# A change to a kernel

A Trainium2 kernel in Tile for eight cores. Each change is traced through the code before it is run; then its result is given, and at the end why.

## The inputs

From the reference program:

~~~python
kernel_name = 'mk_xattn_ffn_d1_seqx_r4_38bf6c'
~~~

The reference program's inputs, by name, type and shape, before any split over the cores:

~~~text
x: bfloat16 [4, 1024, 256]
ctx_1024: bfloat16 [4, 154, 256]
L0_xattn_Wq: bfloat16 [256, 256]
L0_xattn_Wk: bfloat16 [256, 256]
L0_xattn_Wv: bfloat16 [256, 256]
L0_xattn_Wp: bfloat16 [256, 256]
L0_xattn_bp: bfloat16 [256]
L0_xattn_ln_g: bfloat16 [16]
L0_xattn_ln_b: bfloat16 [16]
L0_ffn_W_gate_router: bfloat16 [256, 8]
L0_ffn_expert_bias: bfloat16 [8]
L0_ffn_Wg: bfloat16 [8, 256, 192]
L0_ffn_Wu: bfloat16 [8, 256, 192]
L0_ffn_Wd: bfloat16 [8, 192, 256]
L0_ffn_Wg_s: bfloat16 [256, 192]
L0_ffn_Wu_s: bfloat16 [256, 192]
L0_ffn_Wd_s: bfloat16 [192, 256]
~~~

## The kernel

This version passes the check below.

~~~python
import contextlib
import numpy as np
from concourse import mybir
import concourse.bass as bass
F16 = mybir.dt.float16
BF = mybir.dt.bfloat16
F32 = mybir.dt.float32
I32 = mybir.dt.int32
A = mybir.ActivationFunctionType
OP = mybir.AluOpType
AX = mybir.AxisListType
NK = 154
NR = NK - 128
H = 256
GU = 768
WE = GU + 512
def input_shard_spec():
    return {
        "x": (("core_a", "core_b"), "hbm", None),
        "ctx_1024": (("core_a", "core_b"), None, None),
    }
def _constants():
    c = {}
    eye = np.eye(128)
    blk = np.kron(np.eye(8), np.ones((16, 16))) / 16.0
    p = np.arange(128)
    c["ident"] = eye
    c["center"] = eye - blk
    c["quad"] = (p[:, None] // 32 == np.arange(4)[None, :]).astype(np.float64)
    c["par"] = ((p[:, None] // 16) % 2 == np.arange(2)[None, :]).astype(np.float64)
    c["one"] = (p[:, None] % 32 == 16 - 16 * np.arange(2)[None, :]).astype(np.float64)
    c["desc"] = np.tile(8.0 - np.arange(8), (128, 1))
    c["blk"] = blk
    c["ones"] = np.ones((128, 128))
    onesm = np.zeros((128, 2, 32))
    onesr = np.zeros((128, 2, 128))
    for q in range(2):
        onesm[:, q, 16 * q : 16 * q + 16] = 1
        for j in range(4):
            onesr[32 * j : 32 * j + NR, q, 32 * j + 16 * q : 32 * j + 16 * q + 16] = 1
    c["onesm"] = onesm.reshape(128, 64)
    c["onesr"] = onesr.reshape(128, 256)
    off, parts, o = {}, [], 0
    for k, v in c.items():
        off[k] = (o, v.shape[1])
        o += v.shape[1]
        parts.append(v)
    return np.concatenate(parts, 1).astype(np.float16), off
def kernel(tc, ins, outs):
    nc = tc.nc
    ctab, coff = _constants()
    cdram = nc.inline_tensor(ctab, name="ctab")
    x_d = ins["x"][0]
    ctx_d = ins["ctx_1024"][0]
    g = lambda n: ins["L0_" + n]
    PE, ACT, DVE, POOL = nc.tensor, nc.scalar, nc.vector, nc.gpsimd
    E = mybir.EngineType
    with contextlib.ExitStack() as held:
        sb = held.enter_context(tc.sbuf_pool(name="sb", bufs=1))
        ps = held.enter_context(tc.psum_pool(name="ps", bufs=1))
        T = lambda shape, dt, name: sb.tile(shape, dt, name=name)
        R = lambda shape, dt, name, bufs=2: sb.tile(shape, dt, name=name, tag=name, bufs=bufs)
        big = [ps.tile([128, 2, 512], F32, name=f"big{i}") for i in range(2)]
        one = [ps.tile([128, 512], F32, name=f"one{i}") for i in range(4)]
        turns = {"big": 0, "m": 0}
        banks = lambda i: (big[i][:, 0, :], big[i][:, 1, :]) if i < 2 else (one[2][:], one[3][:])
        def nextbig():
            turns["big"] += 1
            return big[turns["big"] % 2]
        def nextm():
            turns["m"] += 1
            return one[2 + turns["m"] % 2]
        w3 = lambda t, n: t[:].rearrange("p (a b) -> p a b", b=n)
        cst = T([128, ctab.shape[1]], F16, "cst")
        def C(name, lo=0, hi=None):
            o, w = coff[name]
            return cst[:, o + lo : o + (w if hi is None else hi)]
        x = T([128, 4, 256], BF, "x")
        cx = T([77, 2, 256], BF, "cx")
        wq = T([128, 2, 256], BF, "wq")
        wk = T([128, 2, 256], BF, "wk")
        wv = T([128, 2, 256], BF, "wv")
        wp = T([128, 2, 256], BF, "wp")
        gb = T([128, 2], BF, "gb")
        gr = T([1, 32], BF, "gr")
        bp = T([1, 256], BF, "bp")
        wr = T([128, 2, 8], BF, "wr")
        eb = T([128, 8], BF, "eb")
        we = T([128, 9, WE], BF, "we")
        wgu = we[:, :, 0:GU].rearrange("p e (c f) -> p e c f", c=2)
        wd = we[:, :, GU:WE].rearrange("p e (c f) -> p e c f", c=2)
        w2 = lambda n: g(n)[:].rearrange("(c p) d -> p c d", p=128)
        ks = lambda w: w.rearrange("(c p) f -> p c f", p=128)
        s1 = coff["blk"][0]
        xd = x_d.rearrange("(h p t) d -> p h t d", h=2, t=2)
        nc.sync.dma_start(out=cst[:, :s1], in_=cdram[:, :s1])
        nc.scalar.dma_start(out=wq[:], in_=w2("xattn_Wq"))
        nc.gpsimd.dma_start(out=cx[:], in_=ctx_d[:, :].rearrange("(p k) d -> p k d", k=2))
        nc.sync.dma_start(out=x[:, 0:2, :], in_=xd[:, 0])
        nc.scalar.dma_start(out=wk[:], in_=w2("xattn_Wk"))
        nc.sync.dma_start(out=x[:, 2:4, :], in_=xd[:, 1])
        nc.sync.dma_start(out=gr[:, 0:16], in_=g("xattn_ln_g")[:].unsqueeze(0))
        nc.sync.dma_start(out=gr[:, 16:32], in_=g("xattn_ln_b")[:].unsqueeze(0))
        ACT.preload_act_table_set("natural_log_exp_and_others")
        with nc.allow_non_contiguous_dma(reason="16 layer-norm scales, one per partition"):
            nc.gpsimd.dma_start(
                out=gb[:, 0:1], in_=g("xattn_ln_g")[:].unsqueeze(0).unsqueeze(2).broadcast_to([8, 16, 1])
            )
            nc.gpsimd.dma_start(
                out=gb[:, 1:2], in_=g("xattn_ln_b")[:].unsqueeze(0).unsqueeze(2).broadcast_to([8, 16, 1])
            )
        nc.sync.dma_start(out=cst[:, s1:], in_=cdram[:, s1:])
        nc.sync.dma_start(out=wv[:], in_=w2("xattn_Wv"))
        nc.sync.dma_start(out=wp[:], in_=w2("xattn_Wp"))
        nc.sync.dma_start(out=bp[:], in_=g("xattn_bp")[:].unsqueeze(0))
        nc.sync.dma_start(out=wr[:], in_=ks(g("ffn_W_gate_router")[:]))
        nc.sync.dma_start(out=eb[:], in_=g("ffn_expert_bias")[:].partition_broadcast(128))
        nc.sync.dma_start(out=wgu[:, 8, :, 0:192], in_=ks(g("ffn_Wg_s")[:]))
        nc.sync.dma_start(out=wgu[:, 8, :, 192:256], in_=ks(g("ffn_Wu_s")[:, 128:192]))
        nc.sync.dma_start(out=wgu[:, 8, :, 256:384], in_=ks(g("ffn_Wu_s")[:, 0:128]))
        nc.sync.dma_start(out=wd[:, 8, 0, :], in_=g("ffn_Wd_s")[0:128, :])
        nc.sync.dma_start(out=wd[0:64, 8, 1, :], in_=g("ffn_Wd_s")[128:192, :])
        for e in range(8):
            nc.sync.dma_start(out=wgu[:, e, :, 0:192], in_=ks(g("ffn_Wg")[e]))
            nc.sync.dma_start(out=wgu[:, e, :, 192:256], in_=ks(g("ffn_Wu")[e][:, 128:192]))
            nc.sync.dma_start(out=wgu[:, e, :, 256:384], in_=ks(g("ffn_Wu")[e][:, 0:128]))
        nc.sync.dma_start(out=wd[:, 0:8, 0, :], in_=g("ffn_Wd")[:, 0:128, :].rearrange("e p d -> p e d"))
        nc.sync.dma_start(out=wd[0:64, 0:8, 1, :], in_=g("ffn_Wd")[:, 128:192, :].rearrange("e p d -> p e d"))
        warm = T([128, 512], F16, "warm")
        DVE.memset(warm[:], 0.0)
        def keep_warm(n, bank=None):
            for _ in range(n):
                PE.matmul(bank or big[0][:, 1, :], warm[:, 0:128], warm[:], start=True, stop=True)
        keep_warm(5)
        eps = T([128, 1], F32, "eps")
        DVE.memset(eps[:], 1e-5)
        mhalf = T([128, 2], F32, "mhalf")
        DVE.memset(mhalf[:], -0.5)
        ctxT = T([128, 2, 160], BF, "ctxT")
        krem = T([128, 2, 2, 4, 32], F16, "krem")
        vm = T([128, 2, 8, 2, 16], F16, "vm")
        vr = T([128, 2, 2, 4, 2, 16], F16, "vr")
        h1s, h0s, sgs = (
            [[T([128, w], F16, f"{n}_{h}{i}") for i in range(3)] for h in range(2)]
            for n, w in (("h1", H), ("h0", H), ("sg", 512))
        )
        yss = [T([128, 256], F32, f"ys_{i}") for i in range(2)]
        for t in (ctxT, krem, vm, vr, *h1s[0], *h1s[1]):
            DVE.memset(t[:], 0.0)
        ident, center, quad, desc = C("ident"), C("center"), C("quad"), C("desc")
        msk = T([128, 2, 2], F32, "msk_par")
        gq = T([128, 2, 2], F32, "gq")
        bk = T([128, 2], F32, "bk")
        ebf = T([128, 8], F32, "ebf")
        def turn(src, mat, name, copy, dt=F16):
            dst = T([128, 2, 256], dt, name)
            pt = w3(nextm(), 256)
            for cc in range(2):
                for oc in range(2):
                    PE.matmul(
                        pt[:, cc, oc * 128 : oc * 128 + 128], src[:, oc, cc * 128 : cc * 128 + 128], mat,
                        start=True, stop=True,
                    )
            copy(dst[:], pt)
            return dst
        stx = T([128, 4, 6], F32, "stx")
        mvx = T([128, 4, 2], F32, "mvx")
        evx = T([128, 4, 1], BF, "evx")
        xT = T([128, 2, 2, H], F16, "xT")
        px = big[1][:].rearrange("p h (c t) -> p h c t", c=2)
        qh = [T([128, 2, 2, H], F16, f"qh{h}") for h in range(2)]
        qn = [T([128, 2, H], F16, f"qn{h}") for h in range(2)]
        ql = [T([128, 2, H], F32, f"ql{h}") for h in range(2)]
        qr = [T([128, 2, H], F32, f"qr{h}") for h in range(2)]
        qsq = [T([128, 2, H], BF, f"qsq{h}") for h in range(2)]
        xc = T([128, 4, 256], F16, "xc")
        def turn_x(h):
            for t in range(2):
                for cc in range(2):
                    PE.matmul(
                        big[1][:, h, cc * H + t * 128 : cc * H + t * 128 + 128],
                        xc[:, 2 * h + t, cc * 128 : cc * 128 + 128], ident, start=True, stop=True,
                    )
        def xstats(h):
            ts, hs = (2 * h, 2 * h + 1), slice(2 * h, 2 * h + 2)
            for t in ts:
                DVE.bn_stats(stx[:, t, :], x[:, t, :])
            for t in ts:
                DVE.bn_aggr(mvx[:, t, :], stx[:, t, :])
            for t in ts:
                DVE.tensor_scalar(xc[:, t, :], x[:, t, :], mvx[:, t, 0:1], None, OP.subtract)
            POOL.tensor_scalar(evx[:, hs], mvx[:, hs, 1:2], 1e-5, 1e-5, OP.add, OP.mult)
        def q_matmul(h, pq):
            for oc in range(2):
                for cc in range(2):
                    PE.matmul(
                        pq[:, oc, :], wqT[:, cc, oc * 128 : oc * 128 + 128], xT[:, h, cc, :],
                        start=(cc == 0), stop=(cc == 1),
                    )
        def q_eps(h, pqv):
            for t in range(2):
                PE.matmul(
                    pqv[:, :, t * 128 : t * 128 + 128], evx[:, 2 * h + t, :].broadcast_to([128, 128]),
                    ident.unsqueeze(1).broadcast_to([128, 2, 128]), start=(t == 0), stop=False, skip_group_check=True,
                )
        def q_var(h, pqv):
            PE.matmul(pqv, C("blk"), qsq[h][:], start=False, stop=True, skip_group_check=True)
        def q_scale(h, c, pq):
            DVE.tensor_tensor(qn[h][:, c], pq[:, c], qr[h][:, c], OP.mult)
            for par in range(2):
                (DVE, POOL)[par].tensor_scalar(
                    qh[h][:, par, c], qn[h][:, c], gq[:, 0, par : par + 1], gq[:, 1, par : par + 1], OP.mult, OP.add
                )
        gsq = T([1, 32], F32, "gsq")
        lim = T([1, 4], F32, "lim")
        unsafe = T([1, 1], I32, "unsafe")
        ksq = T([128, 2, 160], BF, "ksq")
        kl = T([128, 2, 160], F32, "kl")
        kr = T([128, 2, 160], F32, "kr")
        kn = T([128, 2, 160], F16, "kn")
        kp = T([128, 2, 2, 160], F16, "kp")
        half = lambda t: w3(t, H)
        pq0, pqv0, pq1, pqv1 = half(one[0]), half(one[1]), half(one[3]), half(one[1])
        pk = one[2][:, 0:320].rearrange("p (a b) -> p a b", b=160)
        pkv = one[3][:, 0:320].rearrange("p (a b) -> p a b", b=160)
        ptc = one[1][:, 0:308].rearrange("p (c k m) -> p c k m", c=2, k=2)
        wvT = T([128, 2, 256], BF, "wvT")
        wpT = T([128, 2, 256], BF, "wpT")
        ctxR = T([128, 2, 4, 32], BF, "ctxR")
        pv, pvr = one[2][:, 0:256], one[2][:, 256:512]
        def turn_w(src, dst, bank, copy):
            pt = w3(bank, 256)
            for cc in range(2):
                for oc in range(2):
                    PE.matmul(
                        pt[:, cc, oc * 128 : oc * 128 + 128], src[:, oc, cc * 128 : cc * 128 + 128], ident,
                        start=True, stop=True,
                    )
            copy(dst[:], pt)
        held.enter_context(tc.manual_schedule(engines={E.PE, E.Activation, E.DVE, E.Pool}))
        POOL.tensor_copy(msk[:, 0, :], C("par"))
        POOL.tensor_copy(msk[:, 1, :], C("one"))
        for i in range(2):
            POOL.tensor_tensor(gq[:, i, :], msk[:, 0, :], gb[:, i : i + 1].broadcast_to([128, 2]), OP.mult)
        turns["m"] = 0
        wqT = turn(wq, center, "wqT", ACT.copy)
        keep_warm(1)
        wkT = turn(wk, center, "wkT", ACT.copy)
        xstats(0)
        for cc in range(2):
            for kc in range(2):
                PE.matmul(
                    ptc[:, cc, kc, :], cx[:, kc, cc * 128 : cc * 128 + 128], ident[0:77, 0:77],
                    start=True, stop=True,
                )
        DVE.tensor_copy(ctxT[:, :, 0:NK], ptc.rearrange("p c k m -> p c (k m)"))
        POOL.tensor_copy(ctxR[:], ctxT[:, :, 128:160].unsqueeze(2).broadcast_to([128, 2, 4, 32]))
        turn_x(0)
        ACT.copy(xT[:, 0], px[:, 0])
        for oc in range(2):
            for cc in range(2):
                PE.matmul(
                    pk[:, oc, :], wkT[:, cc, oc * 128 : oc * 128 + 128], ctxT[:, cc, :],
                    start=(cc == 0), stop=(cc == 1),
                )
        ACT.activation(ksq[:], pk, A.Square)
        keep_warm(1)
        xstats(1)
        q_matmul(0, pq0)
        ACT.activation(qsq[0][:], pq0, A.Square)
        turn_x(1)
        PE.matmul(pkv, C("blk"), ksq[:], start=True, stop=True)
        ACT.activation(kl[:], pkv, A.Ln, bias=eps[:])
        q_eps(0, pqv0)
        q_var(0, pqv0)
        ACT.activation(kr[:], kl[:], A.Exp, scale=-0.5)
        ACT.activation(ql[0][:], pqv0, A.Ln)
        ACT.activation(qr[0][:], ql[0][:], A.Exp, scale=-0.5)
        DVE.tensor_tensor(gsq[:], gr[:], gr[:], OP.mult)
        POOL.tensor_tensor(bk[:], gq[:, 1, :], msk[:, 1, :], OP.add)
        DVE.tensor_copy(xT[:, 1], px[:, 1])
        DVE.tensor_reduce(lim[:, 0:1], gsq[:, 0:16], AX.X, OP.max)
        DVE.tensor_reduce(lim[:, 1:2], gsq[:, 16:32], AX.X, OP.add)
        POOL.tensor_scalar(lim[:, 2:3], lim[:, 0:1], 16.0, lim[:, 1:2], OP.mult, OP.add)
        POOL.tensor_scalar(lim[:, 3:4], lim[:, 2:3], 75.0, None, OP.is_le)
        POOL.tensor_scalar(unsafe[:], lim[:, 3:4], -1.0, 1.0, OP.mult, OP.add)
        DVE.tensor_tensor(kn[:], pk, kr[:], OP.mult)
        for par in range(2):
            (DVE, POOL)[par].tensor_scalar(
                kp[:, par], kn[:], gq[:, 0, par : par + 1], bk[:, par : par + 1], OP.mult, OP.add
            )
        q_matmul(1, pq1)
        q_eps(1, pqv1)
        ACT.activation(qsq[1][:], pq1, A.Square)
        turn_w(wv, wvT, big[0][:, 0, :], ACT.copy)
        q_var(1, pqv1)
        for cc in range(2):
            PE.matmul(pv, ctxT[:, cc, 0:128], wvT[:, cc, :], start=(cc == 0), stop=(cc == 1))
        for cc in range(2):
            PE.matmul(pvr, ctxR[:, cc], wvT[:, cc, :], start=(cc == 0), stop=(cc == 1), skip_group_check=True)
        q_scale(0, 0, pq0)
        flag = nc.values_load(
            unsafe[0:1, 0:1], engines=[E.PE, E.DVE], min_val=0, max_val=1,
            skip_runtime_bounds_check_because="a comparison's result",
        )
        def keys_rest(c):
            for par in range(2):
                POOL.tensor_tensor(
                    krem[:, par, c, :, 0:NR],
                    kp[:, par, c, 128:NK].unsqueeze(1).broadcast_to([128, 4, NR]),
                    quad.unsqueeze(2).broadcast_to([128, 4, NR]),
                    OP.mult,
                )
        mneg = T([128, 4, 2, 16], F16, "mneg")
        mx = T([128, 4], F32, "mx")
        def shift(h, cs):
            with tc.If(flag > 0):
                for t in range(2):
                    for c in cs:
                        for par in range(2):
                            DVE.memset(mneg[:], 0.0)
                            for jj in range(2):
                                s = big[1][:, 1, :]
                                for u in range(2):
                                    r = slice(64 * jj + 32 * u, 64 * jj + 32 * u + 32)
                                    PE.matmul(
                                        s[:, u * H : u * H + NK], qh[h][r, par, c, t * 128 : t * 128 + 128],
                                        kp[r, par, c, 0:NK], start=True, stop=True,
                                    )
                                DVE.tensor_reduce(
                                    mx[:, 2 * jj : 2 * jj + 2], s.rearrange("p (a b) -> p a b", b=H)[:, :, 0:NK], AX.X, OP.max
                                )
                            DVE.tensor_scalar(mneg[:, :, 1 - par, 0], mx[:], -1.0, None, OP.mult)
                            PE.matmul(big[1][:, 1, 0:128], mneg[:], ident, start=True, stop=True)
                            qs = qh[h][:, par, c, t * 128 : t * 128 + 128]
                            DVE.tensor_tensor(qs, big[1][:, 1, 0:128], qs, OP.add)
        x2 = T([128, 4, 256], F32, "x2")
        hT = T([128, 2, 2, H], F16, "hT")
        po, psm = [one[c][:, 0:H] for c in range(2)], [one[c][:, H : 2 * H] for c in range(2)]
        rs = [T([128, 2, H], F32, f"rs{h}") for h in range(2)]
        oT = [T([128, 2, H], F16, f"oT{h}") for h in range(2)]
        def scores(h, c, jj):
            s = one[2] if jj == 2 else nextbig()
            if jj == 2:
                p = R([128, 1, 2 * H], BF, "pr_", 3)
                for par in range(2):
                    PE.matmul(
                        s[:, par * H : par * H + H], krem[:, par, c], qh[h][:, par, c, :], start=True, stop=True
                    )
                ACT.activation(p[:, 0, :], s[:], A.Exp, scale=0.5)
            else:
                p = R([128, 2, 2 * H], BF, "p", 6)
                for par in range(2):
                    for u in range(2):
                        j = 2 * jj + u
                        r = slice(32 * j, 32 * j + 32)
                        PE.matmul(
                            s[:, u, par * H : par * H + H], kp[r, par, c, 0:128], qh[h][r, par, c, :],
                            start=True, stop=True,
                        )
                ACT.activation(p[:], s[:], A.Exp, scale=0.5)
            return p
        def values(c, pa, pb):
            for dst, w in ((psm, "onesm"), (po, None)):
                for par in range(2):
                    for j in range(4):
                        r = slice(32 * j, 32 * j + 32)
                        lw = vm[:, par, 4 * c + j] if w is None else C("onesm", 32 * par, 32 * par + 32)
                        PE.matmul(
                            dst[c][r, :], lw, (pa, pb)[j // 2][:, j % 2, par * H : par * H + H],
                            start=(dst is psm and par == 0), stop=False, skip_group_check=True,
                            tile_position=(0, 32 * j),
                        )
        def values_rest(c, p):
            for dst, w in ((psm, "onesr"), (po, None)):
                for par in range(2):
                    lw = vr[:, par, c] if w is None else C("onesr", 128 * par, 128 * par + 128)
                    PE.matmul(
                        dst[c], lw, p[:, 0, par * H : par * H + H], start=False, stop=(par == 1),
                        skip_group_check=True,
                    )
        def normalise(h, c):
            if (h, c) in ((0, 0), (0, 1)):
                DVE.reciprocal(rs[h][:, c, :], psm[c])
            else:
                ls = T([128, H], F32, f"ls{h}{c}")
                ACT.activation(ls[:], psm[c], A.Ln)
                ACT.activation(rs[h][:, c, :], ls[:], A.Exp, scale=-1.0)
        def weigh(h, c):
            DVE.tensor_tensor(oT[h][:, c, :], po[c], rs[h][:, c, :], OP.mult)
        def place_v():
            v4 = pv.rearrange("p (cj q d) -> p cj q d", q=2, d=16)
            vr5 = pvr.rearrange("p (c j q d) -> p c j q d", c=2, j=4, q=2)
            for par in range(2):
                DVE.tensor_copy(vm[:, par, :, par, :], v4[:, :, par, :])
            for c in range(2):
                for par in range(2):
                    DVE.tensor_tensor(
                        vr[:, par, c, :, par, :], vr5[:, c, :, par, :], quad.unsqueeze(2).broadcast_to([128, 4, 16]),
                        OP.mult,
                    )
        wts = T([128, 4, 8], F32, "wts")
        slw = T([128, 4, 8], F32, "slw")
        lst = [T([1, 16], I32, f"lst{h}") for h in range(2)]
        def proj_x(h, py):
            for t in range(2):
                PE.matmul(
                    py[:, t, :], C("ones")[0:1, :], bp[:], start=(t == 0), stop=False, skip_group_check=True
                )
                PE.matmul(py[:, t, :], ident, x[:, 2 * h + t, :], start=False, stop=False, skip_group_check=True)
        def proj(h, py, c):
            for t in range(2):
                PE.matmul(
                    py[:, t, :], oT[h][:, c, t * 128 : t * 128 + 128], wpT[:, c, :], start=False, stop=(c == 1),
                    skip_group_check=True,
                )
        B = lambda name, h, shape=(128, 2, 8), dt=F32: T(list(shape), dt, f"{name}{h}")
        st = [B("st", h, (128, 2, 6)) for h in range(2)]
        mv = [B("mv", h, (128, 2, 2)) for h in range(2)]
        rstd = [B("rstd", h, (128, 2, 1)) for h in range(2)]
        hh = [B("hh", h, (128, 2, 256), F16) for h in range(2)]
        nb = [B("nb", h, (128, 2, 1)) for h in range(2)]
        z, rz, sc, bs, top, mk = ([B(n, h) for h in range(2)] for n in ("z", "rz", "sc", "bs", "top", "mk"))
        act = [B("act", h, dt=F16) for h in range(2)]
        ws = [B("ws", h, (128, 2, 1)) for h in range(2)]
        key, srt = ([B(n, h, (128, 8)) for h in range(2)] for n in ("key", "srt"))
        hit = [B("hit", h, (1, 8)) for h in range(2)]
        eq = [B("eq", h, (128, 8, 8)) for h in range(2)]
        pw = [B("pw", h, (128, 2, 8, 8)) for h in range(2)]
        def norm_stats(h, py, t):
            DVE.bn_stats(st[h][:, t, :], py[:, t, :])
        def norm_scale(h):
            for t in range(2):
                DVE.bn_aggr(mv[h][:, t, :], st[h][:, t, :])
            DVE.tensor_scalar_add(rstd[h][:], mv[h][:, :, 1:2], 1e-5)
            POOL.tensor_tensor(rstd[h][:], rstd[h][:], mhalf[:].unsqueeze(2), OP.pow)
        def norm_apply(h, py, t, on_act):
            if not on_act:
                DVE.tensor_scalar(
                    hh[h][:, t, :], py[:, t, :], mv[h][:, t, 0:1], rstd[h][:, t, :], OP.subtract, OP.mult
                )
            else:
                DVE.scalar_tensor_tensor(nb[h][:, t, :], mv[h][:, t, 0:1], -1.0, rstd[h][:, t, :], OP.mult, OP.mult)
                ACT.activation(hh[h][:, t, :], py[:, t, :], A.Identity, bias=nb[h][:, t, :], scale=rstd[h][:, t, :])
        def norm_turn(h, bank):
            ph = bank.bitcast(F16)[:, 0:512].rearrange("p (c t) -> p c t", c=2)
            for t in range(2):
                for cc in range(2):
                    PE.transpose(ph[:, cc, t * 128 : t * 128 + 128], hh[h][:, t, cc * 128 : cc * 128 + 128], ident)
            (DVE.tensor_copy, ACT.copy)[h](hT[:, h], ph)
        def route_scores(h, bank):
            pr = bank[:, 0:16].rearrange("p (t e) -> p t e", t=2)
            for t in range(2):
                for cc in range(2):
                    PE.matmul(
                        pr[:, t, :], hT[:, h, cc, t * 128 : t * 128 + 128], wr[:, cc, :],
                        start=(t == 0 and cc == 0), stop=(cc == 1), skip_group_check=True,
                    )
            DVE.tensor_scalar(z[h][:], pr, 1e-6, -80.0, OP.add, OP.max)
            ACT.activation(sc[h][:], z[h][:], A.Silu)
            DVE.reciprocal(rz[h][:], z[h][:])
        def route_pick(h):
            DVE.tensor_tensor(sc[h][:], sc[h][:], rz[h][:], OP.mult)
            DVE.tensor_tensor(bs[h][:], sc[h][:], ebf[:].unsqueeze(1).broadcast_to([128, 2, 8]), OP.add)
            for t in range(2):
                DVE.max(top[h][:, t, :], bs[h][:, t, :])
            DVE.tensor_tensor(act[h][:], bs[h][:], top[h][:, :, 1:2].broadcast_to([128, 2, 8]), OP.is_ge)
        def route_list(h, bank):
            pc = bank[:, 256:264]
            for t in range(2):
                PE.matmul(pc, C("ones"), act[h][:, t, :], start=(t == 0), stop=(t == 1))
            POOL.tensor_tensor(mk[h][:], act[h][:], sc[h][:], OP.mult)
            DVE.scalar_tensor_tensor(key[h][:], pc, 0.5, desc, OP.is_gt, OP.mult)
            DVE.max(srt[h][:], key[h][:])
            DVE.tensor_scalar(lst[h][:, 0:8], srt[h][0:1, :], -float(WE), 8.0 * WE, OP.mult, OP.add)
            DVE.tensor_scalar(hit[h][:], srt[h][0:1, :], 0.5, None, OP.is_gt)
            with nc.allow_low_precision(reason="a count of at most eight"):
                DVE.tensor_reduce(lst[h][:, 8:9], hit[h][:], AX.X, OP.add)
        def route_weights(h):
            hs = slice(2 * h, 2 * h + 2)
            DVE.tensor_reduce(ws[h][:], mk[h][:], AX.X, OP.add)
            DVE.tensor_scalar_add(ws[h][:], ws[h][:], 1e-20)
            DVE.reciprocal(ws[h][:], ws[h][:])
            POOL.tensor_tensor(wts[:, hs, :], mk[h][:], ws[h][:].broadcast_to([128, 2, 8]), OP.mult)
            DVE.tensor_tensor(
                eq[h][:], srt[h][:].unsqueeze(2).broadcast_to([128, 8, 8]),
                desc.unsqueeze(1).broadcast_to([128, 8, 8]), OP.is_equal,
            )
            for t in range(2):
                POOL.tensor_tensor(
                    pw[h][:, t], eq[h][:], wts[:, 2 * h + t, :].unsqueeze(1).broadcast_to([128, 8, 8]), OP.mult
                )
        def route_slots(h):
            DVE.tensor_reduce(slw[:, 2 * h : 2 * h + 2, :], pw[h][:], AX.X, OP.add)
        mine = T([128, 4, 256], BF, "mine")
        nh, ny, nd = [0, 0], [0], [1]
        def gate_up(h, off, gu):
            x, y = banks(gu)
            for m in range(3):
                for cc in range(2):
                    lo = cc * 384 + m * 128
                    lw = wgu[:, 8, cc, m * 128 : m * 128 + 128] if off is None else flat[:, bass.ds(off + lo, 128)]
                    PE.matmul(
                        (x, x, y)[m][:, (m % 2) * H : (m % 2) * H + H], lw, hT[:, h, cc, :],
                        start=(cc == 0), stop=(cc == 1), skip_group_check=True,
                    )
            i = nh[h] % 3
            nh[h] += 1
            ACT.activation(sgs[h][i][:], x, A.Silu)
            return off, x, y, sgs[h][i], h0s[h][i], h1s[h][i]
        def hidden(off, x, y, sg, h0, h1):
            DVE.tensor_tensor(h0[:], y[:, 0:H], sg[:, 0:H], OP.mult)
            DVE.tensor_tensor(h1[0:64, :], x[64:128, H : 2 * H], sg[0:64, H : 2 * H], OP.mult)
            return off, h0, h1
        def shared_down(h, py, off, h0, h1):
            for t in range(2):
                tt = slice(t * 128, t * 128 + 128)
                PE.matmul(py[:, t, :], h0[:, tt], wd[:, 8, 0, :], start=False, stop=False, skip_group_check=True)
                PE.matmul(py[:, t, :], h1[:, tt], wd[:, 8, 1, :], start=False, stop=True, skip_group_check=True)
            ACT.copy(x2[:, 2 * h : 2 * h + 2, :], py)
        def down(h, j, off, h0, h1, last=False):
            nd[0] += 1
            pd = w3(one[nd[0] % 2], 256)
            ws = [flat[:, bass.ds(off + GU + 256 * c, 256)] for c in range(2)]
            for t in range(2):
                tt = slice(t * 128, t * 128 + 128)
                PE.matmul(pd[:, t, :], h0[:, tt], ws[0], start=(t == 0), stop=False, skip_group_check=True)
                PE.matmul(pd[:, t, :], h1[:, tt], ws[1], start=False, stop=True, skip_group_check=True)
            for t in range(2):
                tt = 2 * h + t
                xt = x2[:, tt, :]
                dst = mine[:, tt, :] if last else xt
                if last or t == 0:
                    DVE.scalar_tensor_tensor(dst, pd[:, t, :], slw[:, tt, j : j + 1], xt, OP.mult, OP.add)
                else:
                    ys = yss[ny[0] % 2]
                    ny[0] += 1
                    ACT.activation(ys[:], pd[:, t, :], A.Copy, scale=slw[:, tt, j : j + 1])
                    POOL.tensor_tensor(dst, ys[:], xt, OP.add)
        flat = we[:].rearrange("p e f -> p (e f)")
        def offset(h, j):
            return nc.values_load(
                lst[h][0:1, j : j + 1], engines=[E.PE], min_val=0, max_val=8 * WE,
                skip_runtime_bounds_check_because="at most eight experts are active, the first two always",
            )
        def more(h, n, j, prev, gu):
            with tc.If(n > j) as cmp:
                cur = gate_up(h, offset(h, j), gu[j % 2])
                cur = (j, *hidden(*cur))
                down(h, *prev)
                if j < 7:
                    more(h, n, j + 1, cur, gu)
                else:
                    down(h, *cur, last=True)
            with cmp.Else():
                down(h, *prev, last=True)
        def number(h):
            return nc.values_load(
                lst[h][0:1, 8:9], engines=[E.PE, E.Activation, E.DVE, E.Pool], min_val=2, max_val=8,
                skip_runtime_bounds_check_because="between two and eight experts are active",
            )
        py0, py1 = w3(one[3], 256), w3(one[2], 256)
        every = T([128, 2, 8, 512], BF, "every")
        cc = held.enter_context(tc.collective(replica_groups=[list(range(8))], shared_outs=[every[:]], sems=2))
        shift(0, [0])
        p00 = scores(0, 0, 0)
        q_scale(0, 1, pq0)
        keys_rest(0)
        p01 = scores(0, 0, 1)
        ACT.activation(ql[1][:], pqv1, A.Ln)
        ACT.activation(qr[1][:], ql[1][:], A.Exp, scale=-0.5)
        shift(0, [1])
        place_v()
        pr0 = scores(0, 0, 2)
        keys_rest(1)
        p10 = scores(0, 1, 0)
        for c in range(2):
            q_scale(1, c, pq1)
        POOL.tensor_copy(ebf[:], eb[:])
        POOL.memset(wd[64:128, :, 1, :], 0.0)
        p11 = scores(0, 1, 1)
        keep_warm(1, one[1][:])
        shift(1, [0, 1])
        values(0, p00, p01)
        values_rest(0, pr0)
        normalise(0, 0)
        pr1 = scores(0, 1, 2)
        turn_w(wp, wpT, one[3], DVE.tensor_copy)
        keep_warm(1, one[1][:])
        q00 = scores(1, 0, 0)
        q01 = scores(1, 0, 1)
        weigh(0, 0)
        values(1, p10, p11)
        values_rest(1, pr1)
        normalise(0, 1)
        qr0 = scores(1, 0, 2)
        q10 = scores(1, 1, 0)
        proj_x(0, py0)
        proj(0, py0, 0)
        weigh(0, 1)
        values(0, q00, q01)
        values_rest(0, qr0)
        q11 = scores(1, 1, 1)
        proj(0, py0, 1)
        normalise(1, 0)
        qr1 = scores(1, 1, 2)
        norm_stats(0, py0, 0)
        norm_stats(0, py0, 1)
        norm_scale(0)
        weigh(1, 0)
        values(1, q10, q11)
        values_rest(1, qr1)
        normalise(1, 1)
        norm_apply(0, py0, 0, False)
        norm_apply(0, py0, 1, False)
        proj_x(1, py1)
        proj(1, py1, 0)
        keep_warm(1)
        norm_turn(0, big[1][:, 0, :])
        weigh(1, 1)
        route_scores(0, big[1][:, 1, :])
        proj(1, py1, 1)
        sha = gate_up(0, None, 0)
        norm_stats(1, py1, 0)
        norm_stats(1, py1, 1)
        keep_warm(2, one[1][:])
        route_pick(0)
        norm_scale(1)
        route_list(0, one[0])
        keep_warm(2, one[1][:])
        sha = hidden(*sha)
        norm_apply(1, py1, 1, True)
        norm_apply(1, py1, 0, False)
        route_weights(0)
        oa = [offset(0, 0)]
        a0 = gate_up(0, oa[0], 1)
        oa += [offset(0, j) for j in range(1, 4)]
        norm_turn(1, one[0][:])
        shared_down(0, py0, *sha)
        a0 = (0, *hidden(*a0))
        a1 = gate_up(0, oa[1], 0)
        route_scores(1, one[1])
        route_slots(0)
        a2 = gate_up(0, oa[2], 1)
        a1 = (1, *hidden(*a1))
        route_pick(1)
        down(0, *a0)
        shb = gate_up(1, None, 0)
        a2 = (2, *hidden(*a2))
        route_list(1, one[1])
        down(0, *a1)
        a3 = gate_up(0, oa[3], 1)
        shb = hidden(*shb)
        route_weights(1)
        down(0, *a2)
        shared_down(1, py1, *shb)
        ob = [offset(1, j) for j in range(4)]
        b0 = gate_up(1, ob[0], 0)
        a3 = (3, *hidden(*a3))
        route_slots(1)
        n0 = number(0)
        b1 = gate_up(1, ob[1], 1)
        b0 = (0, *hidden(*b0))
        more(0, n0, 4, a3, (0, 2))
        od = outs[0][:].rearrange("b (r h p t) d -> p h (b r) (t d)", r=2, h=2, t=2)
        def send(h):
            cc.remote_dma_broadcast_einops(
                every[:, h], mine[:, 2 * h : 2 * h + 2, :].rearrange("p t d -> p (t d)"), remote_sem=cc.sems[h],
                repeat="R p f -> S p R f",
            )
            cc.wait_inc(cc.sems[h], 16, acquire=[every[:, h]])
        def store(h, engines):
            for k, eng in enumerate(engines):
                w = 8 // len(engines)
                rr = slice(k * w, k * w + w)
                eng.dma_start(out=od[:, h, rr], in_=every[:, h, rr])
        with tc.manual_schedule(engines={E.Pool, E.SP}):
            send(0)
            store(0, (nc.sync, nc.sync))
            b2 = gate_up(1, ob[2], 0)
            b1 = (1, *hidden(*b1))
            down(1, *b0)
            b3 = gate_up(1, ob[3], 1)
            b2 = (2, *hidden(*b2))
            down(1, *b1)
            n1 = number(1)
            b3 = (3, *hidden(*b3))
            down(1, *b2)
            more(1, n1, 4, b3, (0, 2))
            send(1)
            store(1, (nc.sync, nc.scalar))
~~~

## The check

Each version is built for the chip and then run in the instruction-level simulator with its race detector on. The run must end, and the outputs must be finite and agree with the reference within bounds. A version can fail by a data race, a semaphore race, a deadlock, NaN or inf, wrong values, a read of memory that it has not written, or a refusal by the build. The simulator fills memory that was never written with NaN and refuses most reads of bytes that still belong to an earlier tile. Tile gives a tile its slot at its first write; tiles of one tag take their slots in the order in which the code first writes them, while other ready work may be reordered; a deadlock over slots is found when the kernel is built.

## Change 1, to the kernel above

~~~diff
--- before.py
+++ after.py
@@ -2,6 +2,7 @@
 import numpy as np
 from concourse import mybir
 import concourse.bass as bass
+from concourse.libnrt import PhysicalAddress, get_dma_mask_from_physical, logical_to_physical_core_id
 F16 = mybir.dt.float16
 BF = mybir.dt.bfloat16
 F32 = mybir.dt.float32
@@ -126,6 +127,7 @@
             nc.sync.dma_start(out=wgu[:, e, :, 256:384], in_=ks(g("ffn_Wu")[e][:, 0:128]))
         nc.sync.dma_start(out=wd[:, 0:8, 0, :], in_=g("ffn_Wd")[:, 0:128, :].rearrange("e p d -> p e d"))
         nc.sync.dma_start(out=wd[0:64, 0:8, 1, :], in_=g("ffn_Wd")[:, 128:192, :].rearrange("e p d -> p e d"))
+        pid = nc.sync.partition_id()
         warm = T([128, 512], F16, "warm")
         DVE.memset(warm[:], 0.0)
         def keep_warm(n, bank=None):
@@ -664,19 +666,24 @@
         more(0, n0, 4, a3, (0, 2))
         od = outs[0][:].rearrange("b (r h p t) d -> p h (b r) (t d)", r=2, h=2, t=2)
         def send(h):
-            cc.remote_dma_broadcast_einops(
-                every[:, h], mine[:, 2 * h : 2 * h + 2, :].rearrange("p t d -> p (t d)"), remote_sem=cc.sems[h],
-                repeat="R p f -> S p R f",
-            )
-            cc.wait_inc(cc.sems[h], 16, acquire=[every[:, h]])
-        def store(h, engines):
-            for k, eng in enumerate(engines):
-                w = 8 // len(engines)
-                rr = slice(k * w, k * w + w)
-                eng.dma_start(out=od[:, h, rr], in_=every[:, h, rr])
+            for arm in tc.SwitchCoreId([E.Pool]):
+                rank = arm.logical % 8
+                chip = [logical_to_physical_core_id(arm.logical - rank + r, arm.node_id_4) for r in range(8)]
+                masks = [get_dma_mask_from_physical(c, chip[0]) for c in chip]
+                to = PhysicalAddress.from_phys(chip[0], node_id=arm.node_id_4)
+                cc.remote_dma(
+                    every[:, h, rank, :], mine[:, 2 * h : 2 * h + 2, :].rearrange("p t d -> p (t d)"),
+                    remote_sem=cc.sems[h], pid=to.pnc, routing_id=to.rid, dma_engine_mask=masks[rank],
+                )
+                if rank == 0:
+                    cc.wait_inc(cc.sems[h], sum(m.bit_count() for m in masks), acquire=[every[:, h]])
+        def store(h):
+            with tc.If(pid == 0):
+                for rr in (slice(0, 4), slice(4, 8)):
+                    nc.sync.dma_start(out=od[:, h, rr], in_=every[:, h, rr])
         with tc.manual_schedule(engines={E.Pool, E.SP}):
             send(0)
-            store(0, (nc.sync, nc.sync))
+            store(0)
             b2 = gate_up(1, ob[2], 0)
             b1 = (1, *hidden(*b1))
             down(1, *b0)
@@ -688,4 +695,4 @@
             down(1, *b2)
             more(1, n1, 4, b3, (0, 2))
             send(1)
-            store(1, (nc.sync, nc.scalar))
+            store(1)
~~~

### Trace

1. The diff, hunk by hunk.
   - Import: adds `PhysicalAddress`, `get_dma_mask_from_physical` and `logical_to_physical_core_id`.
   - After the weight loads: `pid = nc.sync.partition_id()`, a register value on SP.
   - `send(h)`: the broadcast becomes one `cc.remote_dma` per arm of `tc.SwitchCoreId([E.Pool])`. It touches `mine[:, 2h:2h+2, :]`, `every[:, h, rank, :]` and `cc.sems[h]`. `cc.wait_inc` moves under `if rank == 0`, with a computed count instead of 16.
   - `store(h)`: loses its engine argument. Two SP stores of `every[:, h, rr]` into `od[:, h, rr]` sit under `tc.If(pid == 0)`.
   - Call sites: `store(0)` and `store(1)`. The second store on the scalar queue for h = 1 is gone.

2. Names and operands. The three imported names are used only in `send`. `E.Pool` is in scope, since `E = mybir.EngineType` precedes it. `arm.logical`, `arm.node_id_4`, `to.pnc` and `to.rid` belong to the helpers, whose bodies are left out. No on-chip tile is added, so the space sum does not change.

3. Shapes of the transfer. `mine` is [128, 4, 256] BF. For h = 0, tiles 0 and 1 rearrange to [128, 512]; for h = 1, tiles 2 and 3 do. `every` is [128, 2, 8, 512], so `every[:, h, rank, :]` is [128, 512] BF. Both sides carry 1024 bytes per partition, dim 0 is the partition, and the last dim is contiguous. The dtypes match, so there is no cast. This closes on the two declarations.

4. Do the slots match the old gather order? The old einops pattern `"R p f -> S p R f"` put rank R in column R. The new arm with `rank` 0 writes column 0, an arm with `rank` 3 writes column 3, and one with `rank` 7 writes column 7. The eight columns are disjoint, and together they fill `every[:, h]` on the target. Order is preserved by `every[:, h, rank, :]`.

5. Which core is the target? For logical id 5, `arm.logical - rank + r` runs 0 to 7, and `chip[0]` is logical 0. For an id of 8 to 15 it would be the first core of that group. `to` is built from `chip[0]` in every arm, so all eight sends land on the group's core 0, its own included. On the other seven cores, no remote write into `every` remains.

6. Does the new wait count match what arrives? The old count was 16 for eight senders, which is two increments per sender. The new one is `sum(m.bit_count() for m in masks)`, where sender r uses `masks[r]`, computed by the same expression in its own arm. If each engine in the mask posts one increment, the sum over r is exactly the arrivals at core 0. The Trainium skill's DMA page says only the full increment means that all data has landed, an intermediate value not showing which bytes have. The wait takes the full sum, so it is sound under that reading. The body of `remote_dma` is left out; nothing printed contradicts the reading.

7. Do the two halves share a semaphore? `send(0)` uses `cc.sems[0]` and `send(1)` uses `cc.sems[1]`, with `sems=2` declared. An early h = 1 arrival cannot meet the h = 0 wait. On cores 1 to 7 these semaphores are neither incremented nor waited on by these lines, so no wait there is left unsatisfied. No deadlock is visible.

8. Is `mine` complete before it is sent? `send(0)` follows `more(0, n0, 4, a3, (0, 2))`, whose every path ends in `down(..., last=True)`. That writes `mine[:, tt, :]` for tt 0 and 1, both on DVE through the `last or t == 0` branch. `send(1)` follows `more(1, ...)` likewise for tt 2 and 3. The remote DMA reads the tracked tile `mine`, so the dependency is drawn. The two halves read disjoint tiles, and the second `more` does not write the first half.

9. Can the store on core 0 read before the data lands? The store reads `every[:, h, rr]`, and `cc.wait_inc(..., acquire=[every[:, h]])` covers that whole half inside the rank 0 arm. Core 0 executes that arm, and SP's reads follow the acquire. On cores 1 to 7 there is no acquire, but `tc.If(pid == 0)` skips the reads, so unwritten `every` is not read. The guard closes a read of uninitialised SBUF there. `pid` is produced on SP, and the If body issues only from `nc.sync`.

10. Does losing the scalar queue matter? Both stores of h = 1 now go from SP to disjoint halves, `slice(0, 4)` and `slice(4, 8)`, so no ordering between them is needed. All eight rows are covered on core 0.

11. Who now writes `outs[0]` on the other cores? Every write to it passes through `od`, and `od` appears only in `store`. Before the change, each of the eight cores stored 2 halves × 8 rows, the whole output, into its own `outs[0]`. Had that been one shared buffer, eight unordered writers would have met there. The full store on each core therefore points to one output per core. After the change, with `pid` = 0 both halves are written; with `pid` = 3 none is; with `pid` = 7 none is. No Else branch and no other DMA writes it.

12. What would a reader of those seven outputs see? The check fills unwritten memory with NaN, so an output taken from core 3 is entirely NaN. Whether outputs are compared on all cores or only on core 0 is not printed. The passing code supplies a full replica to every core, and no output sharding is declared beside `input_shard_spec`. The replica looks required, though the deliberate guard leaves the other reading open.

13. Weighing. Shapes, columns, the wait count and the store's order close. The riskiest new access for a pass is core 0's read of `every[:, h, rr]`, closed by the `wait_inc` with its acquire. The one fault left is certain on every schedule if all cores' outputs are compared: seven outputs stay at the NaN fill because of `tc.If(pid == 0)`. The forecast is NaN in an output, with real doubt over which cores are compared.

Verdict before the run: it produces NaN or inf (chance of passing: 42 in 100).

### Result

The version passed the check.

## Why change 1 passed

A near version read memory that it had not written, or went out of bounds:

~~~text
concourse.bass_interp.WorkerFailure: Worker process crashed during simulation: 7 (exit code 1)
Worker 7 raised RuntimeError: Attempt to read data for sbuf tensor every_393 (id: 126) accessed memory that's uninitialized
~~~

From that version to this one:

~~~diff
--- before.py
+++ after.py
@@ -128,4 +128,5 @@
         nc.sync.dma_start(out=wd[:, 0:8, 0, :], in_=g("ffn_Wd")[:, 0:128, :].rearrange("e p d -> p e d"))
         nc.sync.dma_start(out=wd[0:64, 0:8, 1, :], in_=g("ffn_Wd")[:, 128:192, :].rearrange("e p d -> p e d"))
+        pid = nc.sync.partition_id()
         warm = T([128, 512], F16, "warm")
         DVE.memset(warm[:], 0.0)
@@ -677,12 +678,11 @@
                 if rank == 0:
                     cc.wait_inc(cc.sems[h], sum(m.bit_count() for m in masks), acquire=[every[:, h]])
-        def store(h, engines):
-            for k, eng in enumerate(engines):
-                w = 8 // len(engines)
-                rr = slice(k * w, k * w + w)
-                eng.dma_start(out=od[:, h, rr], in_=every[:, h, rr])
+        def store(h):
+            with tc.If(pid == 0):
+                for rr in (slice(0, 4), slice(4, 8)):
+                    nc.sync.dma_start(out=od[:, h, rr], in_=every[:, h, rr])
         with tc.manual_schedule(engines={E.Pool, E.SP}):
             send(0)
-            store(0, (nc.sync, nc.sync))
+            store(0)
             b2 = gate_up(1, ob[2], 0)
             b1 = (1, *hidden(*b1))
@@ -696,3 +696,3 @@
             more(1, n1, 4, b3, (0, 2))
             send(1)
-            store(1, (nc.sync, nc.scalar))
+            store(1)
~~~

The riskiest place is the read of `every[:, h, rr]` by the stores. Each arm's `cc.remote_dma` targets `chip[0]`, so only core 0's `every` is filled, and only the `rank == 0` arm declares a count with `acquire=[every[:, h]]`. The near version called `store(0, (nc.sync, nc.sync))` on every core. Worker 7 then read its own `every`, into which nothing had been written, and the message names that tensor: "accessed memory that's uninitialized". The message does not name the reading instruction, but the stores are the only printed lines that read `every`, and they are the lines that the repair guards.

`with tc.If(pid == 0):` keeps that read off the other seven cores.

On core 0, `wait_inc` itself holds no engine: it makes later accesses of `every[:, h]` wait for the count. The store comes after the switch's join, so it waits for the largest count over the arms, the rank 0 sum of `m.bit_count()` over eight masks; the join pads the other arms up to it. All eight columns have then landed. The rule on unwritten reads comes from the check and the message; the waiting rule comes from the tools' settled behaviour. The pass shows that one full result, stored by core 0, satisfies the check.

The trace in hindsight. Steps 12 and 13 went wrong. Step 11 read the eight full stores as one output per core, which the pass does not refute; step 12 turned that into "The replica looks required", and step 13 rested the forecast on it. An old program that stores eight copies does not show that eight are compared. The printed code points the other way without settling it: all eight sends go to `chip[0]`, and the guard `tc.If(pid == 0)` matches that target for both halves, so one core holds and stores the complete result. The NaN fill that step 12 cites is stated in the check; what no printed line supports is that those seven outputs are compared.

Step 7 says that cores 1 to 7 have no wait on these semaphores. By the settled rules the join pads the other arms up to the rank 0 total, so the absence of a hang rests on that padding. Step 9 rightly found the guard that closes the uninitialised read; the verdict rested on another supposed fault, the seven unwritten outputs.

To carry over. When an all-to-all exchange becomes a gather to one core, check that every read of the gathered buffer is guarded to that core and follows its declared count. Copies that the old version stored redundantly do not show that each one is required.
